# A change to a kernel

A Trainium2 kernel in raw Bass. Each change is traced through the code before it is run; then its result is given, and at the end why.

## The inputs

From the reference program:

~~~python
kernel_name = 'mk_gnn_ffn_d2_gnn_r8_f85f87'
~~~

The reference program's inputs, by name, type and shape:

~~~text
x: float32 [6250, 256]
src: int32 [200000]
dst: int32 [200000]
L0_gnn_W: float32 [256, 8, 32]
L0_gnn_att_src: float32 [8, 32]
L0_gnn_att_dst: float32 [8, 32]
L0_gnn_bias: float32 [256]
L0_ffn_gamma: float32 [256]
L0_ffn_beta: float32 [256]
L0_ffn_Wr: float32 [256, 8]
L0_ffn_br: float32 [8]
L0_ffn_W1: float32 [8, 256, 512]
L0_ffn_b1: float32 [8, 512]
L0_ffn_W2: float32 [8, 512, 256]
L0_ffn_b2: float32 [8, 256]
L1_gnn_W_f: float32 [128, 256]
L1_gnn_W_b: float32 [128, 256]
L1_gnn_bias_param: float32 [256]
L1_ffn_gate_w: float32 [256, 8]
L1_ffn_gate_b: float32 [8]
L1_ffn_w1: float32 [8, 256, 1024]
L1_ffn_b1: float32 [8, 1024]
L1_ffn_w2: float32 [8, 1024, 256]
L1_ffn_b2: float32 [8, 256]
~~~

## The kernel

This version passes the check below. Parts that the changes do not touch are left out, as marked.

~~~python
from contextlib import ExitStack
import concourse.bass as bass
from concourse import mybir
F32 = mybir.dt.float32
BF16 = mybir.dt.bfloat16
I32 = mybir.dt.int32
ALU = mybir.AluOpType
ACT = mybir.ActivationFunctionType
AX = mybir.AxisListType
P = 128
EPS = 1e-5
NEG_BIG = -1.0e38
CH = 16
ZCOLS = 1024
SUB = 2
STEPS = 8
TILES = STEPS * SUB
# ... lines 18 to 26 left out
class Shapes:
    def __init__(self, x, src, gat_W, w1, w2):
        self.N, self.D = x.shape
        self.E = src.shape[0]
        self.H = gat_W.shape[1]
        self.HD = gat_W.shape[2]
# ... lines 33 to 38 left out
        self.HW = self.HD + 1
        self.W = self.H * self.HW + 1
# ... lines 41 to 55 left out
class Core:
    def __init__(self, nc, ctx):
        self.nc, self.ctx = nc, ctx
# ... lines 59 to 68 left out
    def sb(self, ctx, name, shape, dt=F32):
        return ctx.enter_context(self.nc.sbuf_tensor(name, shape, dt))
    def ps(self, ctx, name, shape, dt=F32):
        return ctx.enter_context(self.nc.psum_tensor(name, shape, dt))
# ... lines 73 to 85 left out
class RoundTable:
    def __init__(self, nc, engine, row, depth, lag, top):
        self.nc, self.engine, self.row, self.depth, self.lag, self.top = nc, engine, row, depth, lag, top
        self.at = {}
    def fetch(self, i):
# ... lines 91 to 93 left out
        _, values = self.nc.values_load_multi_w_load_instructions(
            self.row[:, bass.ds(start + skip, n)], engines=(self.engine,), min_val=0, max_val=self.top,
            skip_runtime_bounds_check_because="the table's rows were clamped to their range when they were built")
# ... lines 97 to 126 left out
def setup(k, S, ins, C):
# ... lines 128 to 130 left out
    ch = k.sem("setup_chain")
    tr = k.sem("wfb_transposed")
    with ExitStack() as ctx:
# ... lines 134 to 139 left out
        pt = k.ps(ctx, "wfb_ps", [P, 4, P])
# ... lines 141 to 143 left out
        loads = [
            *[(C.waug[:, t, 0:S.W - 1].rearrange("p (h c) -> p h c", c=S.HW)[:, :, 0:S.HD],
# ... lines 146 to 169 left out
        def _(dve):
            c = Chain(dve, ch)
            dve.wait_ge(io, 3)
            c.mark(dve.tensor_copy(C.iota[:, :], ii[:, :]))
            c.mark(dve.tensor_scalar(C.ident[:, :], tri_i[:, :], 0.0, None, ALU.is_equal))
# ... lines 175 to 181 left out
            for a in range(2):
                for t in range(2):
                    heads = C.waug[:, t, 0:S.W - 1].rearrange("p (h c) -> p h c", c=S.HW)
                    own = heads[:, :, S.HD] if a == 0 else C.waug[:, t, S.W - 1:S.W - 1 + S.H]
                    prod = tmp[:, :].rearrange("p (h d) -> p h d", h=S.H)
                    c.link(dve.tensor_tensor(prod, heads[:, :, 0:S.HD],
                                             att[:, a, :].rearrange("p (h d) -> p h d", h=S.H), ALU.mult))
# ... lines 189 to 192 left out
        def _(pe):
            pe.wait_ge(ch, 7)
            pe.wait_ge(ld, 16 * len(loads))
            for t in range(2):
                for a in range(2):
                    last = pe.transpose(pt[:, 2 * t + a, :], wraw[:, a, t * P:(t + 1) * P], C.ident[:, :])
            last.then_inc(tr, 1)
def project_nodes(k, S, C, tag, x_res, rhs, n_out, out_sb, xn_all=None, load_x=None, affine=None, zeroed=()):
# ... lines 201 to 215 left out
    with ExitStack() as ctx:
# ... lines 217 to 224 left out
        pt = k.ps(ctx, f"{tag}_pt", [P, 2, 512])
        po = k.ps(ctx, f"{tag}_po", [P, 2, 512])
# ... lines 227 to 249 left out
        def _(dve):
            if load_x is not None:
                dve.wait_ge(xl, 1 + 16 * (S.NT // GROUP + 1))
            def group(g, first):
                for r in range(passes):
# ... lines 255 to 268 left out
                    for j in range(GROUP):
# ... lines 270 to 274 left out
                        dve.tensor_scalar(dst, src[j], mv[:, r, j, 0:1], rs[:, r, j:j + 1],
                                          ALU.subtract, ALU.mult).then_inc(ln, 1)
                        if last and affine:
                            dve.wait_ge(ln, at + (head + 3 * j + 1))
                            dve.tensor_tensor(dst, dst, affine[0][:, :], ALU.mult).then_inc(ln, 1)
# ... lines 280 to 309 left out
        def _(pe):
            def group(g, first):
                def transpose(j):
                    pe.wait_ge(ln, g * ops + (before_last + head + (j + 1) * per_row))
                    if j >= 2:
                        pe.wait_ge(tc, g * GROUP + (j - 1))
                    for c in range(2):
                        last = pe.transpose(pt[:, j % 2, c * P:(c + 1) * P], xn[:, j, c * P:(c + 1) * P],
                                            C.ident[:, :])
                    last.then_inc(tp, 1)
# ... lines 320 to 360 left out
def edge_lists(k, S, ins, T):
# ... lines 362 to 369 left out
    ch = k.sem("edge_lists_chain")
    st = k.sem("edge_lists_stored")
    with ExitStack() as ctx:
# ... lines 373 to 408 left out
        def _(sp):
# ... lines 410 to 412 left out
            def rows(dram, a):
                return dram.rearrange("(g p) c -> p g c", p=P)[:, :, a * BLK:(a + 1) * BLK]
            stores = [(4, rows(T.gat, 0), sf[:, :, :]), (5, rows(T.gat, 1), df[:, :, :]),
                      (7, T.hi[:, :], hi[:, :]), (7, T.lo[:, :], lo[:, :]),
                      (10, rows(T.gat, 2), fs[:, :, :]), (10, rows(T.gat, 3), fe[:, :, :]),
                      (10, rows(T.gnn, 0), val[:, :, :]), (10, rows(T.gnn, 1), low[:, :, :])]
            for n, out, data in stores:
                sp.wait_ge(ch, n)
# ... lines 421 to 423 left out
        def _(dve):
            c = Chain(dve, ch)
# ... lines 426 to 434 left out
            dve.wait_ge(ch, 3)
            c.mark(dve.tensor_copy(hi[:, :], flat(hi_i)))
            c.mark(dve.scalar_tensor_tensor(out=lo[:, :], in0=flat(hi_i), scalar=-float(P), in1=flat(si),
                                            op0=ALU.mult, op1=ALU.add))
            c.mark(dve.scalar_tensor_tensor(out=flat(low), in0=flat(hi_i), scalar=-float(P), in1=flat(si),
                                            op0=ALU.mult, op1=ALU.add))
            c.mark(dve.scalar_tensor_tensor(out=val[:, :, :], in0=di[:, :, own], scalar=float(S.NT), in1=hi_i[:, :, :],
                                            op0=ALU.mult, op1=ALU.add))
            dve.tensor_scalar(flat(fs), flat(fs), NEG_BIG, None, ALU.mult)
            c.mark(dve.tensor_scalar(flat(fe), flat(fe), NEG_BIG, None, ALU.mult))
def edge_tables(k, S, C, ins, T):
    nc = k.nc
    NB, NJ, NQ, SG = S.BLOCKS, S.BATCHES, S.SUPER, S.SG
    GS = P // STEPS
    ld = k.sem("block_ends_loaded")
    ch = k.sem("units_chain")
# ... lines 451 to 470 left out
    with ExitStack() as ctx:
# ... lines 472 to 510 left out
        pw = k.ps(ctx, "unit_rows_ps", [P, 4, 512])
        pg = k.ps(ctx, "vrow_ps", [P, 2, NQ])
        px = k.ps(ctx, "step_sources_ps", [P, SUB, P])
        pt = k.ps(ctx, "codes_ps", [P, 2, 4, P])
# ... lines 515 to 571 left out
        def _(dve):
            c = Chain(dve, ch)
# ... lines 574 to 577 left out
            c.link(dve.tensor_tensor(rep[:, 0, :], rep[:, 0, :], rep[:, 1, :], ALU.mult))
            c.link(dve.tensor_scalar(rep[:, 1, :], C.wiota[0:UNITS, 0:1].to_broadcast([UNITS, P]), 0.0, None,
# ... lines 580 to 601 left out
            def place(m, groups, block_of, shared):
                for j in range(groups):
                    c.link(dve.tensor_scalar(cmp[:, :], wide[:, m, 0, :], kn[:, j:j + 1], 0.0, ALU.is_le, ALU.add,
                                             accum_out=block_of[:, j:j + 1]))
                    c.link(dve.tensor_tensor_reduce(out=junk[:, :], in0=cmp[:, :], in1=wide[:, m, 1, :], scale=1.0,
                                                    scalar=0.0, op0=ALU.mult, op1=ALU.add,
# ... lines 608 to 614 left out
            c.link(dve.tensor_scalar(s0[:, :], sw[:, :], float(P), None, ALU.mult))
# ... lines 616 to 621 left out
            c.link(dve.tensor_scalar(gc[:, :], g[:, :], float(S.CODES), None, ALU.mult))
# ... lines 623 to 632 left out
            c.link(dve.tensor_scalar(node[:, :], pg[:, 0, :], float(QUAD), quad[:, 0:1], ALU.mult, ALU.add))
# ... lines 634 to 638 left out
            c.link(dve.scalar_tensor_tensor(out=C.vlocal[:, :], in0=w_f[:, :], scalar=-float(P), in1=node[:, :],
                                            op0=ALU.mult, op1=ALU.add))
        @block.tensor
        def _(pe):
# ... lines 643 to 650 left out
            for j in range(SG):
# ... lines 652 to 654 left out
                for t in range(SUB):
                    last = pe.transpose(px[:, t, :], sr[:, j, 0, t, :], C.ident[:, :])
                last.then_inc(xp, 1)
            for j in range(NJ):
# ... lines 659 to 661 left out
                for a in range(2):
                    for t in range(2):
                        last = pe.transpose(pt[:, j % 2, 2 * a + t, :], vr[:, j, a, t * P:(t + 1) * P], C.ident[:, :])
                last.then_inc(tp, 1)
            pe.wait_ge(gl, 16)
            pe.matmul(pg[:, 0, :], rep[:, 0, :], gT[:, :], start=True, stop=True)
            pe.matmul(pg[:, 1, :], rep[:, 1, :], gT[:, :], start=True, stop=True).then_inc(gv, 1)
        @block.scalar
        def _(act):
            for j in range(SG):
                act.wait_ge(xp, j + 1)
                nc.scalar.copy(sx[:, j, :, :].rearrange("p k t -> p t k"), px[:, :, :]).then_inc(xc, 1)
            for j in range(NJ):
                act.wait_ge(tp, j + 1)
                for a in range(2):
                    last = nc.scalar.copy(co[:, j, a, :].rearrange("p (u t) -> p t u", t=2),
                                          pt[:, j % 2, 2 * a:2 * a + 2, :])
                last.then_inc(tc, 1)
def gat_edges(k, S, C, T, acc):
    nc = k.nc
    H, HD, HW, W, NT = S.H, S.HD, S.HW, S.W, S.NT
    NB = S.BATCH
    RING = 4
    FEATS = W - 1
    TH = TILES * H
    PIECES = 3
    HALF = TILES // 2
    PART = TILES // 4
    CHAIN = 9
    io = k.sem("gat_iota")
    cn = k.sem("gat_constants_ready")
    wt = k.sem("gat_windows_loaded")
    li = k.sems("gat_sources_loaded", RING)
    lg = k.sems("gat_flags_loaded", RING)
    lt = k.sems("gat_targets_loaded", 2)
    ga = k.sems("gat_rows_gathered", RING)
    ot = k.sem("gat_onehot_T_ready")
    tp = k.sem("gat_onehot_turned")
    oc = k.sem("gat_onehot_copied")
    pv = k.sem("gat_dst_terms_ready")
    vr = k.sem("gat_dst_terms_read")
    us = k.sem("gat_src_terms_packed")
    xt = k.sem("gat_src_terms_turned")
    ct = k.sem("gat_tile_totals_ready")
    cm = k.sem("gat_tile_totals_moved")
    cs = k.sem("gat_tile_carries_ready")
    ce = k.sem("gat_tile_carries_moved")
    mx = k.sem("gat_maxima_ready")
    mt = k.sem("gat_maxima_turned")
    eq = k.sem("gat_exponents_ready")
    ex = k.sem("gat_numerators_ready")
    ms = k.sem("gat_messages_ready")
    rp = k.sem("gat_rescale_ready")
    rs = k.sem("gat_window_rescaled")
    sc = k.sem("gat_step_summed")
    ad = k.sem("gat_step_added")
    ch = k.sem("gat_exponent_chain")
    with ExitStack() as ctx:
        tab = k.sb(ctx, "gat_windows", [1, S.SG * P], I32)
        idx = k.sb(ctx, "gat_sources", [P, RING, TILES], I32)
        fl = k.sb(ctx, "gat_flags", [TH, RING, 2, P])
        lst = k.sb(ctx, "gat_least", [H, RING, 2, TILES])
        loc = k.sb(ctx, "gat_targets", [P, 2, TILES * P], BF16)
        g = k.sb(ctx, "gat_rows", [P, RING, TILES, W])
        oT = k.sb(ctx, "gat_onehot_T", [P, TILES, P], BF16)
        o = k.sb(ctx, "gat_onehot", [P, RING, TILES, P])
        id_b = k.sb(ctx, "gat_ident_bf", [P, P], BF16)
        sel_i = k.sb(ctx, "gat_select_int", [P, TILES], I32)
        tsel = k.sb(ctx, "gat_tile_select", [TH, TILES])
        esel = k.sb(ctx, "gat_head_select", [TH, H])
        eselT = k.sb(ctx, "gat_head_select_T", [H, TH])
        minus = k.sb(ctx, "gat_minus_one", [1, FEATS])
        run = k.sb(ctx, "gat_running", [TH, 2, P])
        rhs = k.sb(ctx, "gat_tile_totals", [TH, 2, TILES])
        cb = k.sb(ctx, "gat_tile_carries", [H, 2, 2, TILES + 1])
        pp = k.sb(ctx, "gat_previous", [H, 1])
        car = k.sb(ctx, "gat_carries", [TH, 2])
        junk = k.sb(ctx, "gat_junk", [TH, 2, TILES])
        u = k.sb(ctx, "gat_src_terms", [P, TH])
        v = k.sb(ctx, "gat_dst_terms", [P, TILES, H])
# ... lines 742 to 749 stand in the diff
        po = k.ps(ctx, "gat_sum_ps", [P, 2, 512])
        block = ctx.enter_context(nc.Block())
        A_TOT, A_CAR, A_PREV, A_RES = 0, 2 * TILES, 4 * TILES, 4 * TILES + H
        def until(eng, sem, value):
            if not isinstance(value, int) or value > 0:
                eng.wait_ge(sem, value)
        def rounds(eng, slot, tail):
            for n in range(RING):
                slot(n, 0, n)
            with eng.Fori(1, NB // RING) as i:
                for a in range(RING):
                    slot(i * RING + a, i, RING + a)
            for n in range(NB, NB + tail):
                slot(n, n // RING, n)
        def windows(engine, first, n):
            _, values = nc.values_load_multi_w_load_instructions(
                tab[0:1, bass.ds(first, n)], engines=(engine,), min_val=0, max_val=NT - 1,
                skip_runtime_bounds_check_because="the windows were clamped to their range when they were built")
            return values
        @block.sync
        def _(sp):
            sp.dma_start(tab[:, :], T.window.rearrange("(b k) -> b k", b=1)).then_inc(wt, 16)
            def slot(n, i, a):
                b = a % RING
                if a >= RING:
                    sp.wait_ge(ga[b], i * (16 * TILES))
                    sp.nop(nofuse=True)
                sp.dma_start(idx[:, b, :], T.idx[bass.ds(n, 1), :, :].rearrange("a p t -> p (a t)")).then_inc(li[b], 16)
                if a >= RING:
                    sp.wait_ge(mx, n - (RING - 1))
                    sp.nop(nofuse=True)
                rows = T.flags[bass.ds(n * TILES, TILES), :]
                sp.dma_start(fl[:, b, :, :].rearrange("p a e -> p (a e)"), rows.unsqueeze(1).to_broadcast([TILES, H, 2 * P]))\
                  .then_inc(lg[b], 16)
                sp.dma_start(lst[:, b, :, :], T.least[:, bass.ds(n * TILES, TILES)].partition_broadcast(H)).then_inc(lg[b], 16)
                if a >= 2:
                    sp.wait_ge(ot, n - 1)
                    sp.nop(nofuse=True)
                sp.dma_start(loc[:, b % 2, :], T.local[bass.ds(n * STEPS, STEPS), :].rearrange("k e -> (k e)").partition_broadcast(P))\
                  .then_inc(lt[b % 2], 16)
            rounds(sp, slot, 0)
        @block.gpsimd
        def _(pool):
            pool.iota(sel_i[:, :], pattern=[[H, TILES]], base=0, channel_multiplier=-1).then_inc(io, 1)
            def slot(n, i, a):
                b = a % RING
                pool.wait_ge(li[b], i * 16 + 16)
                pool.nop(nofuse=True)
                if a >= RING:
                    pool.wait_ge(sc, n * STEPS - STEPS * (RING - 1))
                    pool.nop(nofuse=True)
                for t in range(TILES):
                    pool.indirect_dma_start(
                        out=g[:, b, t, :], out_offset=None, in_=T.h[:, :],
                        in_offset=bass.IndirectOffsetOnAxis(ap=idx[:, b, t:t + 1], axis=0)).then_inc(ga[b], 16)
            rounds(pool, slot, 0)
        @block.scalar
        def _(act):
            def src_terms(k, i, a):
                b = a % RING
                act.wait_ge(ga[b], i * (16 * TILES) + 16 * TILES)
                nc.scalar.copy(u[:, :].rearrange("p (t h) -> p t h", h=H),
                               g[:, b, :, 0:FEATS].rearrange("p t (h c) -> p t h c", c=HW)[:, :, :, HD]).then_inc(us, 1)
# ... lines 813 to 818 stand in the diff
            def onehots(n, a):
                b = a % RING
                if a >= RING:
                    act.wait_ge(sc, n * STEPS - STEPS * (RING - 1))
                for c in range(2):
                    act.wait_ge(tp, n * 2 + (c + 1))
                    nc.scalar.copy(o[:, b, c * HALF:(c + 1) * HALF, :], pT[:, c, :, :]).then_inc(oc, 1)
            def slot(n, i, a):
                if 1 <= a <= NB:
                    src_terms(n - 1, i - (1 if a % RING == 0 else 0), a - 1)
                    numerators(n - 1, a - 1)
                if a < NB:
                    onehots(n, a)
            rounds(act, slot, 1)
        @block.vector
        def _(dve):
            dve.wait_ge(io, 1)
            dve.tensor_copy(run[:, 0, 0:TILES], sel_i[:, :]).then_inc(cn, 1)
            dve.memset(cb[:, :, :, :], NEG_BIG).then_inc(cn, 1)
            dve.memset(z[:, :], 0.0).then_inc(cn, 1)
            dve.memset(q[:, :], 0.0).then_inc(cn, 1)
            dve.memset(minus[:, :], -1.0).then_inc(cn, 1)
            dve.tensor_copy(id_b[:, :], C.ident[:, :]).then_inc(cn, 1)
            dve.memset(acc[:, :, :], 0.0).then_inc(cn, 1)
            dve.wait_ge(cn, 7)
            dve.tensor_scalar(tsel[:, :], run[:, 0, 0:TILES], 0.0, None, ALU.is_le).then_inc(cn, 1)
            dve.tensor_scalar(run[:, 1, 0:TILES], run[:, 0, 0:TILES], -float(H), None, ALU.is_gt).then_inc(cn, 1)
            dve.wait_ge(cn, 9)
            dve.tensor_tensor(tsel[:, :], tsel[:, :], run[:, 1, 0:TILES], ALU.mult).then_inc(cn, 1)
            dve.wait_ge(cn, 10)
# ... lines 849 to 862 stand in the diff
            def carries(k, a):
                b, m = a % RING, a % 2
                if not isinstance(k, int) or k > 0:
                    dve.wait_ge(cs, k)
                dve.wait_ge(cm, k + 1)
                old = cb[:, 1 - m, 0, TILES:TILES + 1]
                dve.tensor_copy(cb[:, m, 0, 0:1], old)
                dve.tensor_tensor(pp[:, :], old, fl[0:H, b, 0, 0:1], ALU.add)
                dve.tensor_tensor_scan(cb[:, m, 0, 1:TILES + 1], lst[:, b, 0, :], pH[0:H, A_TOT:A_TOT + TILES], old,
                                       ALU.add, ALU.max)
                dve.tensor_tensor_scan(cb[:, m, 1, 0:TILES][:, ::-1], lst[:, b, 1, ::-1],
                                       pH[0:H, A_TOT + TILES:A_TOT + 2 * TILES][:, ::-1], NEG_BIG,
                                       ALU.add, ALU.max).then_inc(cs, 1)
            def maxima(k, a):
                b = a % RING
                dve.wait_ge(ce, k + 1)
                for n in range(2):
                    dve.tensor_tensor_reduce(out=junk[:, n, :], in0=pH[:, A_CAR + n * TILES:A_CAR + (n + 1) * TILES],
# ... lines 881 to 887 stand in the diff
            def exponents(k, a):
                dve.wait_ge(pv, k + 1)
                dve.tensor_reduce(v[:, :, :], pV[:, :, :, :].rearrange("p t s h -> p t h s"), AX.X, ALU.add).then_inc(vr, 1)
# ... lines 891 to 897 stand in the diff
                                         op0=ALU.mult, op1=ALU.max).then_inc(ch, 1)
                dve.wait_ge(ch, k * CHAIN + 9)
                until(dve, ex, k)
                dve.tensor_tensor(q[:, 0:TH], z[:, 0:TH], z[:, TH:2 * TH], ALU.subtract)
                dve.tensor_tensor(q[0:1, TH:], z[0:1, 2 * TH:], z[0:1, TH:TH + H], ALU.subtract).then_inc(eq, 1)
            def messages(j, a, n):
                b = a % RING
                if n == 0:
# ... lines 906 to 912 stand in the diff
                dve.wait_ge(rp, j + 1)
                until(dve, ad, j * STEPS)
                rows = window(w)[:, 0:FEATS]
                dve.scalar_tensor_tensor(out=rows, in0=pH[:, A_RES:A_RES + FEATS], scalar=1.0, in1=rows,
                                         op0=ALU.add, op1=ALU.mult).then_inc(rs, 1)
            def add(j, s, w):
                dve.wait_ge(sc, j * STEPS + (s + 1))
                if s:
                    dve.wait_ge(ad, j * STEPS + s)
                else:
                    dve.wait_ge(rs, j + 1)
                dve.tensor_tensor(window(w), window(w), po[:, s % 2, 0:W], ALU.add).then_inc(ad, 1)
            def onehots(n, i, a):
                dve.wait_ge(lt[a % 2], (i * 2 + a % RING // 2) * 16 + 16)
                until(dve, tp, n * 2)
                until(dve, pv, n)
                dve.tensor_scalar(oT[:, :, :].rearrange("p t e -> p (t e)"), loc[:, a % 2, :], C.wiota[:, 0:1], None,
                                  ALU.is_equal).then_inc(ot, 1)
            def slot(n, i, a):
                chain, now, tail = 1 <= a <= NB, 2 <= a <= NB + 1, 3 <= a <= NB + 2
                h = STEPS // 2
                if now and tail:
                    w = windows(mybir.EngineType.DVE, (n - 3) * STEPS + h, STEPS)
                elif now:
                    w = [None] * h + list(windows(mybir.EngineType.DVE, (n - 2) * STEPS, h))
                elif tail:
                    w = windows(mybir.EngineType.DVE, (n - 3) * STEPS + h, h)
                if chain:
                    totals(n - 1, i - (1 if a % RING == 0 else 0), a - 1)
                if tail:
                    for s in (h, h + 1):
                        add(n - 3, s, w[s - h])
                if now:
                    messages(n - 2, a - 2, 0)
                if tail:
                    for s in (h + 2, h + 3):
                        add(n - 3, s, w[s - h])
                if chain:
                    carries(n - 1, a - 1)
                if now:
                    messages(n - 2, a - 2, 1)
                if chain:
                    maxima(n - 1, a - 1)
                if now:
                    rescale(n - 2, w[h])
                    messages(n - 2, a - 2, 2)
                    for s in (0, 1):
# ... lines 960 to 976 stand in the diff
                pe.wait_ge(ex, j + 1)
                pe.wait_ge(oc, j * 2 + 1)
                until(pe, rs, j)
                out = pH[:, A_RES:A_RES + FEATS].rearrange("p (h c) -> p h c", c=HW)
                first = o[0:1, a % RING, 0, :]
                pe.matmul(out, first, f[:, a % 2, :].unsqueeze(2).to_broadcast([1, H, HW]), start=True, stop=False)
                pe.matmul(out, first, minus[:, :].rearrange("p (h c) -> p h c", c=HW), start=False, stop=True).then_inc(rp, 1)
# ... lines 984 to 990 stand in the diff
                          start=True, stop=True).then_inc(cm, 1)
            def move_carries(k, a):
                pe.wait_ge(cs, k + 1)
                until(pe, eq, k)
                for n in range(2):
                    pe.matmul(pH[:, A_CAR + n * TILES:A_CAR + (n + 1) * TILES], eselT[:, :],
                              cb[:, a % 2, n, n:n + TILES], start=True, stop=True)
# ... lines 998 to 1004 stand in the diff
                    pe.wait_ge(ms, j * 4 + (s // 2 + 1))
                if s == 0:
                    pe.wait_ge(oc, j * 2 + 2)
                until(pe, ad, j * STEPS + (s - 1))
                for t in range(SUB):
                    last = pe.matmul(po[:, s % 2, 0:W], o[:, b, s * SUB + t, :], g[:, b, s * SUB + t, :],
                                     start=t == 0, stop=t == SUB - 1)
                last.then_inc(sc, 1)
            def dst_terms(n, w):
                pe.wait_ge(ot, n + 1)
                for c in range(2):
                    until(pe, oc, n * 2 + (c - 1))
                    for t in range(HALF):
                        last = pe.transpose(pT[:, c, t, :], oT[:, c * HALF + t, :], id_b[:, :])
                    last.then_inc(tp, 1)
                until(pe, vr, n)
                for t in range(TILES):
                    last = pe.matmul(pV[:, t, :, :].rearrange("p s h -> p (s h)"), oT[:, t, :],
                                     C.adst[:, bass.ds(w[t // SUB], 1), :].rearrange("p a h -> p (a h)"),
                                     start=True, stop=True)
                last.then_inc(pv, 1)
            def slot(n, i, a):
                chain, now, tail = 1 <= a <= NB, 2 <= a <= NB + 1, 3 <= a <= NB + 2
                h = STEPS // 2
                if a < NB:
                    w = windows(mybir.EngineType.PE, n * STEPS, STEPS)
                if now:
                    factors(n - 2, a - 2)
                if chain:
                    turn_terms(n - 1)
                if tail:
                    for s in (h + 2, h + 3):
                        scatter(n - 3, a - 3, s)
                if chain:
                    move_totals(n - 1)
                if now:
                    for s in (0, 1):
                        scatter(n - 2, a - 2, s)
                if chain:
                    move_carries(n - 1, a - 1)
                    turn_maxima(n - 1)
                if now:
                    for s in (2, 3):
                        scatter(n - 2, a - 2, s)
                if a < NB:
                    dst_terms(n, w)
                if now:
                    for s in (h, h + 1):
                        scatter(n - 2, a - 2, s)
            rounds(pe, slot, 3)
def gat_finish(k, S, C, acc, x_res, x_dram):
    nc = k.nc
    NT, H, HD, HW, D = S.NT, S.H, S.HD, S.HW, S.D
    NG = NT // GROUP
    FEATS = S.W - 1
    xm = k.sem("residual_pad_clear")
    xl = k.sems("residual_x_loaded", 2)
    dn = k.sem("gat_denominators_ready")
    ch = k.sem("gat_finish_chain")
    with ExitStack() as ctx:
        den = k.sb(ctx, "gat_den", [P, NT, H])
        x = k.sb(ctx, "gat_residual", [P, 2, GROUP, D])
        y = k.sb(ctx, "gat_out", [P, GROUP, D])
        block = ctx.enter_context(nc.Block())
        last = NG - 1
        @block.gpsimd
        def _(pool):
            pool.memset(x[:, last % 2, GROUP - 1, :], 0.0).then_inc(xm, 1)
        @block.sync
        def _(sp):
            full, tail = rows_of(x_dram, S)
            sp.wait_ge(xm, 1)
            for g in range(NG):
                b = g % 2
                if g >= 2:
                    sp.wait_ge(ch, 3 * (g - 1))
                if g < last:
                    sp.dma_start(x[:, b, :, :], full[:, g * GROUP:(g + 1) * GROUP, :]).then_inc(xl[b], 16)
                else:
                    sp.dma_start(x[:, b, 0:GROUP - 1, :], full[:, g * GROUP:NT - 1, :]).then_inc(xl[b], 16)
                    sp.dma_start(x[0:S.TAIL, b, GROUP - 1, :], tail).then_inc(xl[b], 16)
        @block.vector
        def _(dve):
            heads = acc[:, :, 0:FEATS].rearrange("p n (h c) -> p n h c", c=HW)
            dve.tensor_scalar(C.out_deg[:, :], acc[:, :, FEATS], 1.0, None, ALU.add).then_inc(dn, 1)
            dve.tensor_scalar(den[:, :, :], heads[:, :, :, HD], 1e-16, None, ALU.add).then_inc(dn, 1)
# ... lines 1091 to 1093 left out
            c = Chain(dve, ch)
            for g in range(NG):
                at = slice(g * GROUP, (g + 1) * GROUP)
                shape = [P, GROUP, H, HD]
                c.link(dve.tensor_tensor(y[:, :, :].rearrange("p n (h d) -> p n h d", h=H), heads[:, at, :, 0:HD],
                                         den[:, at, :].unsqueeze(3).to_broadcast(shape), ALU.mult))
                c.link(dve.tensor_tensor(y[:, :, :], y[:, :, :], C.gat_bias[:, :].unsqueeze(1).to_broadcast([P, GROUP, D]),
# ... lines 1101 to 1113 left out
def gnn_split(k, S, C, T, z, x_res, zb3):
    nc = k.nc
    NG, W = S.NT // GROUP, S.D
    rt = k.sem("degree_roots")
    ch = k.sem("split_chain")
# ... lines 1119 to 1124 left out
    with ExitStack() as ctx:
# ... lines 1126 to 1147 left out
        def _(dve):
            c = Chain(dve, ch)
            dve.wait_ge(rt, 2)
            c.link(dve.reciprocal(C.dinv[:, :, :], sd[:, :, :]))
            def halves(out, data, swap, g):
                for a in range(2):
                    part = slice(a * P, (a + 1) * P)
                    last = dve.tensor_tensor(out[:, :, part], data[:, :, part],
                                             C.dinv[:, a ^ swap, at(g)].unsqueeze(2).to_broadcast([P, GROUP, P]), ALU.mult)
# ... lines 1157 to 1172 left out
        def _(pool):
            for g in range(NG):
                x = x_res[:, at(g), :]
                pool.tensor_tensor(x, x, C.gnn_bias[:, :].unsqueeze(1).to_broadcast([P, GROUP, W]), ALU.add).then_inc(xb, 1)
# ... lines 1177 to 1180 left out
        def _(sp):
            for g in range(NG):
                rows = slice(g * GROUP * P, (g + 1) * GROUP * P)
                sp.wait_ge(pc, 3 * g + 3)
                sp.dma_start(T.zf3[rows, :].rearrange("(i p) d -> p i d", p=P),
                             zf3[:, g % 2, :, :, :].rearrange("p i s d -> p i (s d)")).then_inc(zs[g % 2], 16)
                sp.wait_ge(xb, 2 * g + 2)
                sp.dma_start(T.x[rows, :].rearrange("(i p) d -> p i d", p=P), x_res[:, at(g), :]).then_inc(xs, 16)
# ... lines 1189 to 1191 left out
def gnn_dense(k, S, C, T, z, x_res, zb3, acc):
# ... lines 1193 to 1218 left out
    with ExitStack() as ctx:
# ... lines 1220 to 1234 left out
        pb = k.ps(ctx, "build_ps", [P, 2, 512])
        pt = k.ps(ctx, "turn_ps", [P, 2, 1024], BF16)
        py = k.ps(ctx, "back_ps", [P, 512])
        pm = k.ps(ctx, "merge_ps", [P, 512])
        pf = k.ps(ctx, "front_ps", [P, 2, 512])
        block = ctx.enter_context(nc.Block())
        def until(eng, sem, value):
            if not isinstance(value, int) or value > 0:
                eng.wait_ge(sem, value)
# ... lines 1244 to 1273 left out
        def _(dve):
            dve.wait_ge(io, 2)
            dve.tensor_copy(i2[:, :], i2_i[:, :]).then_inc(io, 1)
            dve.tensor_copy(pat[:, :, :], pat_i[:, :, :].rearrange("p h d -> p (h d)").unsqueeze(2)
                            .to_broadcast([P, CW, HITS])).then_inc(io, 1)
            dve.tensor_copy(io_b[:, :, :], C.iota[:, :].unsqueeze(2).to_broadcast([P, P, HITS])).then_inc(io, 1)
            dve.tensor_copy(id_b[:, :], C.ident[:, :]).then_inc(io, 1)
# ... lines 1281 to 1283 left out
            def onehots(q, r, k, c):
# ... lines 1285 to 1287 left out
                until(dve, bu, q * NC + (c + DUO - DUO * SLOTS))
                at = slice(2 * HITS * c, 2 * HITS * (c + DUO))
                for out, table, w, a in ((ol, io_b, P, 1), (oj, pat, CW, 0)):
                    shape = [P, QUADS, w, HITS]
                    last = dve.tensor_tensor(out[:, n, :, :, :],
                                             ct[:, k % SLOTS, a, at].rearrange("p (u t) -> p u t", t=HITS).unsqueeze(2)
                                             .to_broadcast(shape),
                                             table[:, :, :].unsqueeze(1).to_broadcast(shape), ALU.is_equal)
                last.then_inc(oh, 1)
            def add_front(q, k, c):
# ... lines 1298 to 1301 left out
                until(dve, ya, f - (CHUNKS - 1) if k >= 5 else 0)
                dve.tensor_tensor(yfT[:, at:at + CN], yfT[:, at:at + CN], pf[:, n, 0:CN], ALU.add).then_inc(ya, 1)
            def sum_back(q, k):
                n = (k - 1) % 2
                dve.wait_ge(yb, q)
                until(dve, mg, q - 2)
# ... lines 1308 to 1310 left out
            def add_back(q, k):
                w = dve.value_load(C.swin[0:1, bass.ds(q - 2, 1)], min_val=0, max_val=NT - 1)
                dve.wait_ge(mg, q - 1)
                until(dve, md, q - 2)
                rows = acc[:, bass.ds(w, 2), :].rearrange("p a f -> p (a f)")
                dve.tensor_tensor(rows, rows, pm[:, 0:2 * P], ALU.add).then_inc(md, 1)
# ... lines 1317 to 1348 left out
        def _(pe):
            pe.wait_ge(io, 8)
            def build(q, k, c):
# ... lines 1352 to 1354 left out
                until(pe, ae, q * NC + (c - 1))
# ... lines 1356 to 1360 left out
            def back_and_turn(q, k, g):
                if g == 0:
                    pe.wait_ge(ae, q * NC)
                    until(pe, yr, q - 1)
# ... lines 1365 to 1370 left out
                until(pe, te, q * GROUP + (g - 1 - GROUP))
# ... lines 1372 to 1375 left out
            def merge(q, k):
                pe.wait_ge(yr, q - 1)
                until(pe, md, q - 2)
# ... lines 1379 to 1382 left out
            def front(q, r, k, c):
# ... lines 1384 to 1388 left out
                until(pe, ya, q * HALF + ((c - 1) // 2 - 3 * HALF - 1))
# ... lines 1390 to 1406 left out
def gnn_finish(k, S, C, T, z, acc, x_res):
# ... lines 1408 to 1416 left out
    with ExitStack() as ctx:
        yfT = z[:, :, :].rearrange("p n d -> p (n d)")[:, NT * P:2 * NT * P]
        y = k.sb(ctx, "front_scaled_sb", [P, 2, PER, P])
        pt = k.ps(ctx, "front_turn_ps", [P, 2, PER, P])
        block = ctx.enter_context(nc.Block())
        @block.sync
        def _(sp):
            rows = T.x.rearrange("(i p) d -> p i d", p=P)
            for g in range(NT // GROUP):
                at = slice(g * GROUP, (g + 1) * GROUP)
                sp.dma_start(x_res[:, at, :], rows[:, at, :]).then_inc(xl[g], 16)
        @block.tensor
        def _(pe):
            for n, (a, b) in enumerate(parts):
                if n >= 2:
                    pe.wait_ge(fs, n - 1)
                for i in range(a, b):
                    last = pe.transpose(pt[:, n % 2, i - a, :], yfT[:, i * P:(i + 1) * P], C.ident[:, :])
                last.then_inc(tp, 1)
        @block.vector
        def _(dve):
            for n, (a, b) in enumerate(parts):
# ... lines 1439 to 1442 left out
                dve.tensor_tensor(y[:, n % 2, 0:b - a, :], pt[:, n % 2, 0:b - a, :],
                                  C.dinv[:, 1, a:b].unsqueeze(2).to_broadcast(shape), ALU.mult).then_inc(fs, 1)
# ... lines 1445 to 1450 left out
        def _(pool):
            c = Chain(pool, cb)
            for g in range(NT // GROUP):
                at = slice(g * GROUP, (g + 1) * GROUP)
                back = acc[:, at, :]
                c.link(pool.tensor_tensor(back, back, C.dinv[:, 0, at].unsqueeze(2).to_broadcast([P, GROUP, P]), ALU.mult))
# ... lines 1457 to 1459 left out
def route(k, S, C, tag, tok, logits, bias, choices, n_exp, capacity, idx_put, idx_get, weight, gtab):
    nc = k.nc
    NT, X = S.NT, n_exp
    groups = S.G1 if capacity is None else S.G2
    ch = k.sem(f"{tag}_route_chain")
# ... lines 1465 to 1469 left out
    with ExitStack() as ctx:
# ... lines 1471 to 1474 left out
        both = k.sb(ctx, f"{tag}_both", [P, NT, X])
# ... lines 1476 to 1481 left out
        car = k.sb(ctx, f"{tag}_car", [P, X, NT + 1])
# ... lines 1483 to 1491 left out
        pk = k.ps(ctx, f"{tag}_rank_ps", [P, 512])
        pt = k.ps(ctx, f"{tag}_total_ps", [P, 512])
        block = ctx.enter_context(nc.Block())
        grid = [P, NT, X]
        def wide(v):
            return v.unsqueeze(2).to_broadcast(grid)
        def over(v):
            return v.unsqueeze(1).to_broadcast(grid)
        @block.vector
        def _(dve):
            c = Chain(dve, ch)
# ... lines 1503 to 1506 left out
            def first_of(values, m, out):
                c.link(tt(t0[:, :, :], values[:, :, :], wide(m), ALU.is_equal))
                c.link(ts(t0[:, :, :], t0[:, :, :], -float(X), float(X), ALU.mult, ALU.add))
# ... lines 1510 to 1513 left out
            if choices == 2:
                first_of(lg, mx[:, 0, :], mk[:, 0, :, :])
                c.link(dve.tensor_copy(pv[:, :, :], lg[:, :, :]))
                c.link(ts(t0[:, :, :], mk[:, 0, :, :], 2.0 * NEG_BIG, None, ALU.mult))
# ... lines 1518 to 1525 left out
                c.link(tt(weight[:, 1, :], weight[:, 0, :], kp[:, :], ALU.mult))
                c.link(tt(both[:, :, :], mk[:, 0, :, :], mk[:, 1, :, :], ALU.add))
            else:
# ... lines 1529 to 1533 left out
                c.link(tt(pv[:, :, :], pos[:, :, :], wide(dd[:, :]), ALU.mult))
# ... lines 1535 to 1538 left out
            c.link(tt(both[:, :, :], both[:, :, :], wide(valid[:, :]), ALU.mult))
# ... lines 1540 to 1542 left out
            c.link(dve.memset(car[:, :, 0:1], 0.0))
            for e in range(X):
                c.link(dve.tensor_tensor_scan(car[:, e, 1:NT + 1], zero[:, 0:NT], tot[:, e, :], 0.0, ALU.add, ALU.add))
            c.link(tt(pos[:, :, :], pk[:, 0:NT * X].rearrange("p (n x) -> p n x", x=X),
                      car[:, :, 0:NT].rearrange("p x n -> p n x"), ALU.add))
            if capacity is None:
                c.link(ts(ng_i[:, :], car[:, :, NT], float(tok - 1), None, ALU.add))
# ... lines 1550 to 1553 left out
                c.link(ts(base[:, :], base[:, :], float(tok), None, ALU.mult))
                gg = [P, groups, X]
                c.link(tt(gc[:, :, :], gend[:, :].unsqueeze(1).to_broadcast(gg),
                          C.iota[:, 0:groups].unsqueeze(2).to_broadcast(gg), ALU.is_le))
                c.link(dve.tensor_reduce(gw[:, :], gc[:, :, :], AX.X, ALU.add))
                c.link(ts(gtab[0:1, :], gw[0:1, :], float(X - 1), None, ALU.min))
            else:
                c.link(ts(base[:, :], C.iota[:, 0:X], float(groups * tok // X), None, ALU.mult))
            for n in range(choices):
                def chosen(v, out):
                    c.link(tt(t0[:, :, :], mk[:, n, :, :], v, ALU.mult))
# ... lines 1565 to 1569 left out
                else:
                    c.link(ts(kp[:, :], sl[:, :], float(capacity) - 0.5, None, ALU.is_lt))
                    c.link(tt(weight[:, n, :], weight[:, n, :], kp[:, :], ALU.mult))
                    c.link(tt(kp[:, :], kp[:, :], valid[:, :], ALU.mult))
# ... lines 1574 to 1578 left out
                c.link(tt(sl[:, :], sl[:, :], kp[:, :], ALU.mult))
                c.link(tt(idx_put[:, n, :], sl[:, :], dd[:, :], ALU.add))
        @block.scalar
        def _(act):
            act.wait_ge(ex, 1)
            if choices == 2:
                nc.scalar.activation(kp[:, :], dd[:, :], ACT.Exp).then_inc(eo, 1)
            else:
                nc.scalar.activation(pos[:, :, :], pv[:, :, :], ACT.Exp).then_inc(eo, 1)
# ... lines 1588 to 1593 left out
class SourceCount:
    def __init__(self, k, S, C, T, tag, ctx, first, last, out):
        self.S, self.C, self.T, self.out = S, C, T, out
# ... lines 1597 to 1608 left out
        self.pd = k.ps(ctx, f"{tag}_source_counts", [P, S.NT])
# ... lines 1610 to 1613 left out
    def onehots(self, dve):
        dve.memset(self.zz[:, :], 0.0).then_inc(self.tb, 1)
        dve.tensor_copy(self.io[:, :, :], self.C.iota[:, :].unsqueeze(2).to_broadcast([P, P, 2])).then_inc(self.tb, 1)
        dve.wait_ge(self.tb, 2)
        dve.wait_ge(self.ld, 32)
        def step(i, b, t, first):
# ... lines 1620 to 1622 left out
            for out, data, w in ((self.ohl, self.lo, P), (self.ohh, self.hi, self.S.NT)):
                shape = [P, CH // 2, w, 2]
                last = dve.tensor_tensor(out[:, b, :, :, :],
                                         data[:, at].rearrange("p (u t) -> p u t", t=2).unsqueeze(2).to_broadcast(shape),
                                         self.io[:, 0:w, :].unsqueeze(1).to_broadcast(shape), ALU.is_equal)
# ... lines 1628 to 1646 left out
def put_rows(k, S, tag, xn_all, idx_put, choices, buf, zeroed, count=None):
# ... lines 1648 to 1681 left out
def experts(k, S, C, tag, tok, groups, F, func, xb, yb, w1, b1, w2, b2, expert_of):
# ... lines 1683 to 1685 left out
    D = S.D
# ... lines 1687 to 1695 left out
    with ExitStack() as ctx:
# ... lines 1697 to 1704 left out
        px = k.ps(ctx, f"{tag}_turn_ps", [P, 2, 512])
        ph = k.ps(ctx, f"{tag}_hidden_ps", [P, 2, 512])
        py = k.ps(ctx, f"{tag}_out_ps", [P, 2, 512])
# ... lines 1708 to 1729 left out
        def _(pe):
            def turn(i, b, t, first):
# ... lines 1732 to 1734 left out
                for c in range(2):
                    for q in range(Q):
                        last = pe.transpose(px[:, c, q * P:(q + 1) * P], xr[:, b, q, c * P:(c + 1) * P], C.ident[:, :])
# ... lines 1738 to 1782 left out
def take_rows(k, S, tag, idx_get, choices, weight, buf, x_res, guard, out):
    nc = k.nc
    NT, D = S.NT, S.D
    parts = NT // GROUP
    gt = k.sems(f"{tag}_rows_taken", parts)
    ch = k.sem(f"{tag}_take_chain")
    dn = k.sem(f"{tag}_x_ready")
    st = k.sem(f"{tag}_output_stored")
    with ExitStack() as ctx:
# ... lines 1792 to 1805 left out
        def _(dve):
            c = Chain(dve, ch)
# ... lines 1808 to 1812 left out
            for g in range(parts):
                at = slice(g * GROUP, (g + 1) * GROUP)
                dve.wait_ge(gt[g], 16 * GROUP * choices)
                for n in range(choices):
                    v = y[:, n, at, :]
                    c.link(dve.tensor_tensor(v, v, weight[:, n, at].unsqueeze(2).to_broadcast(shape), ALU.mult))
                    if guard:
# ... lines 1820 to 1822 left out
                        for m in range(3):
                            c.link(dve.copy_predicated(v, ok[:, m, :, :], lim[:, m, :].unsqueeze(1).to_broadcast(shape)))
# ... lines 1825 to 1852 left out
def gnn_moe_kernel(nc, ins, out):
    S = Shapes(ins["x"], ins["src"], ins["L0_gnn_W"], ins["L0_ffn_W1"], ins["L1_ffn_w1"])
    NT, D, H = S.NT, S.D, S.H
    with ExitStack() as top:
        k = Core(nc, top)
        C, T = Namespace(), Namespace()
        C.ident = k.sb(top, "ident", [P, P])
        C.ones = k.sb(top, "ones", [P, P])
        C.iota = k.sb(top, "iota", [P, P])
        C.upper = k.sb(top, "upper", [P, P])
        C.lower = k.sb(top, "lower", [P, P])
        C.wiota = k.sb(top, "wiota", [P, NT])
        C.eps = k.sb(top, "eps", [P, 1])
        C.one = k.sb(top, "one", [P, 1])
        C.waug = k.sb(top, "w_aug", [P, 2, D + 2 * H])
        C.wfb = k.sb(top, "w_fb", [P, 2, D])
        C.wr = k.sb(top, "w_router", [P, 2, S.NX1])
        C.wg = k.sb(top, "w_gate", [P, 2, S.NX2])
        C.br = k.sb(top, "b_router", [P, S.NX1])
        C.bg = k.sb(top, "b_gate", [P, S.NX2])
        C.gat_bias = k.sb(top, "gat_bias", [P, D])
        C.gnn_bias = k.sb(top, "gnn_bias", [P, D])
        C.gamma = k.sb(top, "gamma", [P, D])
        C.beta = k.sb(top, "beta", [P, D])
        C.in_deg = k.sb(top, "in_deg", [P, NT])
        C.out_deg = k.sb(top, "out_deg", [P, NT])
        C.dinv = k.sb(top, "inv_root_degrees", [P, 2, NT])
        C.vnode = k.sb(top, "vrow_nodes", [P, S.SUPER], I32)
        C.vlocal = k.sb(top, "vrow_local", [P, S.SUPER])
        C.swin = k.sb(top, "super_window", [1, S.SUPER], I32)
# ... lines 1883 to 1887 left out
        T.idx = k.dram("gat_batch_sources", [S.SG * P // STEPS, P, TILES], I32)
# ... lines 1889 to 1972 left out
~~~

## The check

Each version is built for the chip and then run in the instruction-level simulator with its race detector on. The run must end, and the outputs must be finite and agree with the reference within bounds. A version can fail by a data race, a semaphore race, a deadlock, NaN or inf, wrong values, a read of memory that it has not written, or a refusal by the build. The simulator fills memory that was never written with NaN and refuses most reads of bytes that still belong to an earlier tile.

## Change 1, to the kernel above

~~~diff
--- before.py
+++ after.py
@@ -742,8 +742,9 @@
         z = k.sb(ctx, "gat_sums", [P, 2 * TH + H])
         q = k.sb(ctx, "gat_exponents", [P, TH + H])
         f = k.sb(ctx, "gat_factors", [1, 2, H])
-        pX = k.ps(ctx, "gat_src_terms_ps", [TH, P])
-        pM = k.ps(ctx, "gat_maxima_ps", [P, TH])
+        pXM = k.ps(ctx, "gat_turned_ps", [P, 2, P])
+        pX, pM = pXM[:, 0, :], pXM[:, 1, :]
+        pW = k.ps(ctx, "gat_numerators_ps", [P, TILES, H])
         pV = k.ps(ctx, "gat_dst_terms_ps", [P, TILES, PIECES, H])
         pH = k.ps(ctx, "gat_small_ps", [P, 512])
         pT = k.ps(ctx, "gat_turn_ps", [P, 2, HALF, P], BF16)
@@ -813,6 +814,7 @@
             def numerators(k, a):
                 b = a % RING
                 act.wait_ge(eq, k + 1)
+                nc.scalar.activation(pW[:, :, :].rearrange("p t h -> p (t h)"), q[:, 0:TH], ACT.Exp)
                 nc.scalar.activation(g[:, b, :, 0:FEATS].rearrange("p t (h c) -> p t h c", c=HW)[:, :, :, HD],
                                      q[:, 0:TH].rearrange("p (t h) -> p t h", h=H), ACT.Exp)
                 nc.scalar.activation(f[:, a % 2, :], q[0:1, TH:TH + H], ACT.Exp).then_inc(ex, 1)
@@ -849,14 +851,14 @@
             dve.tensor_reduce(esel[:, :], C.ident[:, :].rearrange("p (t h) -> p h t", h=H), AX.X, ALU.add).then_inc(cn, 1)
             dve.wait_ge(wt, 16)
             dve.wait_ge(cn, 12)
-            dve.tensor_copy(eselT[:, :], pX[0:H, :]).then_inc(cn, 1)
+            dve.tensor_copy(eselT[:, :], pXM[0:H, 0, :]).then_inc(cn, 1)
             dve.wait_ge(cn, 13)
             def totals(k, i, a):
                 b = a % RING
                 dve.wait_ge(lg[b], i * 32 + 32)
                 dve.wait_ge(xt, k + 1)
-                dve.tensor_tensor_scan(run[:, 0, :], fl[:, b, 0, :], pX[:, :], NEG_BIG, ALU.add, ALU.max).then_inc(ch, 1)
-                dve.tensor_tensor_scan(run[:, 1, ::-1], fl[:, b, 1, ::-1], pX[:, ::-1], NEG_BIG, ALU.add, ALU.max).then_inc(ch, 1)
+                dve.tensor_tensor_scan(run[:, 0, :], fl[:, b, 0, :], pX, NEG_BIG, ALU.add, ALU.max).then_inc(ch, 1)
+                dve.tensor_tensor_scan(run[:, 1, ::-1], fl[:, b, 1, ::-1], pXM[:, 0, ::-1], NEG_BIG, ALU.add, ALU.max).then_inc(ch, 1)
                 dve.wait_ge(ch, k * CHAIN + 2)
                 dve.tensor_scalar(rhs[:, 0, :], tsel[:, :], run[:, 0, P - 1:P], None, ALU.mult)
                 dve.tensor_scalar(rhs[:, 1, :], tsel[:, :], run[:, 1, 0:1], None, ALU.mult).then_inc(ct, 1)
@@ -881,7 +883,7 @@
                                              in1=tsel[:, :], scale=1.0, scalar=0.0, op0=ALU.mult, op1=ALU.add,
                                              accum_out=car[:, n:n + 1]).then_inc(ch, 1)
                 dve.wait_ge(ch, k * CHAIN + 4)
-                dve.tensor_tensor_scan(run[:, 0, :], fl[:, b, 0, :], pX[:, :], car[:, 0:1], ALU.add, ALU.max).then_inc(ch, 1)
+                dve.tensor_tensor_scan(run[:, 0, :], fl[:, b, 0, :], pX, car[:, 0:1], ALU.add, ALU.max).then_inc(ch, 1)
                 dve.wait_ge(ch, k * CHAIN + 5)
                 dve.tensor_tensor_scan(run[:, 1, ::-1], fl[:, b, 1, ::-1], run[:, 0, ::-1], car[:, 1:2],
                                        ALU.add, ALU.max).then_inc(mx, 1)
@@ -891,7 +893,7 @@
                 dve.wait_ge(vr, k + 1)
                 dve.wait_ge(mt, k + 1)
                 dve.tensor_tensor(z[:, 0:TH], u[:, :], v[:, :, :].rearrange("p t h -> p (t h)"), ALU.add).then_inc(ch, 1)
-                dve.tensor_tensor(z[:, TH:2 * TH], pM[:, :], v[:, :, :].rearrange("p t h -> p (t h)"), ALU.add).then_inc(ch, 1)
+                dve.tensor_tensor(z[:, TH:2 * TH], pM, v[:, :, :].rearrange("p t h -> p (t h)"), ALU.add).then_inc(ch, 1)
                 dve.tensor_tensor(z[0:1, 2 * TH:], pH[0:1, A_PREV:A_PREV + H], v[0:1, 0, :], ALU.add).then_inc(ch, 1)
                 dve.wait_ge(ch, k * CHAIN + 8)
                 dve.scalar_tensor_tensor(out=z[:, :], in0=z[:, :], scalar=0.2, in1=z[:, :],
@@ -906,7 +908,8 @@
                     dve.wait_ge(ex, j + 1)
                 rows = g[:, b, n * PART:(n + 1) * PART, 0:FEATS].rearrange("p t (h c) -> p t h c", c=HW)
                 dve.tensor_tensor(rows[:, :, :, 0:HD], rows[:, :, :, 0:HD],
-                                  rows[:, :, :, HD:HW].to_broadcast([P, PART, H, HD]), ALU.mult).then_inc(ms, 1)
+                                  pW[:, n * PART:(n + 1) * PART, :].unsqueeze(3).to_broadcast([P, PART, H, HD]),
+                                  ALU.mult).then_inc(ms, 1)
             def window(w):
                 return acc[:, bass.ds(w, 1), :].rearrange("p a c -> p (a c)")
             def rescale(j, w):
@@ -960,17 +963,18 @@
                         add(n - 2, s, w[h + s])
                 if a < NB:
                     onehots(n, i, a)
+                if now:
+                    messages(n - 2, a - 2, 3)
                 if chain:
                     exponents(n - 1, a - 1)
                 if now:
-                    messages(n - 2, a - 2, 3)
                     for s in (2, 3):
                         add(n - 2, s, w[h + s])
             rounds(dve, slot, 3)
         @block.tensor
         def _(pe):
             pe.wait_ge(cn, 11)
-            pe.transpose(pX[0:H, :], esel[:, :], C.ident[:, :]).then_inc(cn, 1)
+            pe.transpose(pXM[0:H, 0, :], esel[:, :], C.ident[:, :]).then_inc(cn, 1)
             pe.wait_ge(cn, 13)
             pe.wait_ge(wt, 16)
             def factors(j, a):
@@ -984,7 +988,8 @@
             def turn_terms(k):
                 pe.wait_ge(us, k + 1)
                 until(pe, mx, k)
-                pe.transpose(pX[:, :], u[:, :], C.ident[:, :]).then_inc(xt, 1)
+                until(pe, eq, k)
+                pe.transpose(pX, u[:, :], C.ident[:, :]).then_inc(xt, 1)
             def move_totals(k):
                 pe.wait_ge(ct, k + 1)
                 pe.matmul(pH[0:H, A_TOT:A_TOT + 2 * TILES], esel[:, :], rhs[:, :, :].rearrange("p a t -> p (a t)"),
@@ -998,7 +1003,7 @@
                 pe.transpose(pH[0:1, A_PREV:A_PREV + H], pp[:, :], C.ident[0:H, 0:H]).then_inc(ce, 1)
             def turn_maxima(k):
                 pe.wait_ge(mx, k + 1)
-                pe.transpose(pM[:, :], run[:, 1, :], C.ident[:, :]).then_inc(mt, 1)
+                pe.transpose(pM, run[:, 1, :], C.ident[:, :]).then_inc(mt, 1)
             def scatter(j, a, s):
                 b = a % RING
                 if s % 2 == 0:
~~~

### Trace

1. Hunks in order.
- Allocation: `pX` and `pM` become the two 512-byte halves of `pXM` [P,2,P]; new PSUM tensor `pW` [P,TILES,H].
- ACT `numerators`: an extra Exp from `q[:, 0:TH]` to `pW`, ahead of the Exp into `g`.
- DVE `eselT`, `totals`, `maxima`, `exponents`: renamed views of `pXM`.
- DVE `messages`: the multiplier moves from column HD of `g` to `pW`.
- DVE `slot`: `messages(n - 2, a - 2, 3)` moves ahead of `exponents(n - 1, a - 1)`.
- PE: renamed transposes; `turn_terms` gains `until(pe, eq, k)`.

2. Shapes. `esel` [TH,H] is reduced from `C.ident` [128,128] split as `(t h)`, so TH = 128; with TILES = 16, H = 8. `pXM[:, 0, :]` is then the old [TH,P] and `pXM[:, 1, :]` the old [P,TH]. `eselT` takes `pXM[0:H, 0, :]`, the same [8,128] region that the PE set-up transpose writes. The reversed read `pXM[:, 0, ::-1]` keeps the shape of `pX[:, ::-1]`. The views agree.

3. PSUM space. `pV` is 16*3*8*4 = 1536 bytes and `pH` 2048; `pT` is 2*8*128*2 = 4096 and `po` 4096. By whole banks the old count is pX 1, pM 1, pV 1, pH 1, pT 2, po 2, which is 8. The new count is pXM 1, pW 1, then the same six: 8. If allocation packed bytes instead, the old `pV` would begin at 1024, and its 96-byte output at t = 10 (1984 to 2080) would straddle a bank in the passing version, so whole banks are the consistent reading. Sixteen KiB is filled exactly, and `pW` has a bank to itself.

4. Can PE writes and DVE reads collide in the shared bank of `pXM`? The Trainium skill's PSUM page says collisions go by bank and quadrant, so disjoint columns do not help. There are four cases.
- PE writes `pM` in `turn_maxima(k)` after `pe.wait_ge(mx, k + 1)`. The last read of `pX` for k is the first scan in `maxima`, counted on `ch` and awaited before the scan that increments `mx`.
- `totals(k+1)` reads `pX` only after `xt` reaches k+2, posted by `turn_terms(k+1)`, later on the PE queue than `turn_maxima(k)`; that page says matmuls complete in program order.
- DVE reads `pM` in `exponents(k)` after `mt` k+1.
- PE writes `pX` in `turn_terms(k+1)` after `until(pe, eq, k+1)`, and `eq` reaches k+1 at the end of `exponents(k)`, past the `pM` read.

Trips: k = 0 has no `eq` wait and no earlier `pM` read; k = 1 needs eq 1, from `exponents(0)`; k = NB-1 needs eq NB-1, from `exponents(NB-2)`. Each is ordered.

5. Could the new `eq` wait deadlock? In PE slot n, `factors(n-2)` comes before `turn_terms(n-1)` and waits `ex` to n-1. ACT posts that only after `act.wait_ge(eq, k + 1)` with k = n-2, so eq is already n-1. In slot 1 there is no `factors`, and k = 0 skips the wait. The wait adds no new edge.

6. Does either half of `pXM` lose data to the other's transpose? A `first_mm` clears status bits over the bank but not data, per the same page. Neither half accumulates, and each is consumed before the other is written, by step 4. Nothing is lost.

7. Who fills `pW` before `messages` reads it? ACT issues the `pW` Exp, the `g` Exp, then the `f` Exp with `then_inc(ex, 1)`. The PSUM page calls ScalarE and VectorE queues strict FIFO. The passing code likewise lets `ex` cover the uncounted `g` Exp, and `eq` the uncounted first `q` write, so in-order completion is the basis used. `messages(j, a, 0)` has `dve.wait_ge(ex, j + 1)`; parts 1 to 3 follow on the same queue. Part n reads tiles 4n to 4n+3, and four parts cover 16.

8. `pW` has one buffer: can `numerators(k)` overwrite it while `messages(k-1, ..., 3)` still reads? In DVE slot n = k+1, the new order runs `messages(n-2, 3)`, which is j = k-1, then `exponents(n-1)`, which is k and ends by raising `eq` to k+1. ACT writes `pW` for k after that value.
- Slot 2: messages(0,3), exponents(1) posts eq 2, numerators(1) writes.
- Middle slot 10: messages(8,3), exponents(9) posts eq 10, numerators(9).
- Slot NB: messages(NB-2,3), exponents(NB-1), numerators(NB-1).
- Slot NB+1: only messages(NB-1), after which no write follows.

With the old order, part 3 would have come after the release. The moved block closes that, and it also keeps the ACT write and the DVE read of that bank apart.

9. Does the move starve anybody? Part 3 carries no wait of its own. `ms` still counts four per j in order, and PE's `ms` waits are met no later than before. `exponents` still waits on `pv`, `vr`'s own increment and `mt`, none of which depends on DVE reaching it earlier than part 3.

10. Values and other readers. `pW` holds exp of the same fp32 `q` as the HD column. The HD column is still written for `scatter`, which sums denominators and reads after `ms`. The extra read of `q` sits ahead of the `ex` increment, and `exponents(k+1)` holds its `q` write with `until(dve, ex, k+1)`.

11. Legality. ScalarE writing fp32 to PSUM is allowed. In `messages` one input is PSUM and the other SBUF; the scans pair SBUF `fl` with PSUM `pX`; the `z` addition pairs `pM` with SBUF `v`. The PSUM page's limit of one PSUM tensor input per VectorE instruction holds. The broadcast on `pW` is [P,4,8,32] with a zero last step, the same shape as before.

12. Weighing. The riskiest new access is the single-buffered `pW` write by ACT against part 3 of the previous batch; it is closed by the reordered `messages(n - 2, a - 2, 3)` ahead of the `eq` increment. The shared `pXM` bank is closed by `mx` and `eq`. No fault is found, so the forecast is that the check passes.

Verdict before the run: it passes the check (chance of passing: 91 in 100).

### Result

The version passed the check. It also gave the right result on a Trainium2 chip.

## Why change 1 passed

A near version failed with a data race:

~~~text
PsumBankConflict: PSUM bank conflict (core 0): Activation WRITE(gat_numerators_ps) and the earlier DVE READ(gat_numerators_ps) both use PSUM bank 1, partitions 0-31, and nothing orders them: the earlier instruction is DVE instruction #414 and engine Activation is only synchronized with DVE instructions through #413.
Prior Instruction I-2516 : DVE TensorTensor out=[dt.float32@gat_rows_set+3180:[[16960, 128], [265, 4], [33, 8], [1, 32]]] in=[dt.float32@gat_rows_set+3180:[[16960, 128], [265, 4], [33, 8], [1, 32]], dt.float32@gat_numerators_ps_set+96:[[256, 128], [1, 32], [0, 32]]] op=AluOpType.mult  update:S[gat_messages_ready]++1
[cut]
~~~

From that version to this one:

~~~diff
--- before.py
+++ after.py
@@ -745,5 +745,5 @@
         pXM = k.ps(ctx, "gat_turned_ps", [P, 2, P])
         pX, pM = pXM[:, 0, :], pXM[:, 1, :]
-        pW = k.ps(ctx, "gat_numerators_ps", [P, 2, TILES, H])
+        pW = k.ps(ctx, "gat_numerators_ps", [P, TILES, H])
         pV = k.ps(ctx, "gat_dst_terms_ps", [P, TILES, PIECES, H])
         pH = k.ps(ctx, "gat_small_ps", [P, 512])
@@ -815,5 +815,5 @@
                 b = a % RING
                 act.wait_ge(eq, k + 1)
-                nc.scalar.activation(pW[:, a % 2, :, :].rearrange("p t h -> p (t h)"), q[:, 0:TH], ACT.Exp)
+                nc.scalar.activation(pW[:, :, :].rearrange("p t h -> p (t h)"), q[:, 0:TH], ACT.Exp)
                 nc.scalar.activation(g[:, b, :, 0:FEATS].rearrange("p t (h c) -> p t h c", c=HW)[:, :, :, HD],
                                      q[:, 0:TH].rearrange("p (t h) -> p t h", h=H), ACT.Exp)
@@ -909,5 +909,5 @@
                 rows = g[:, b, n * PART:(n + 1) * PART, 0:FEATS].rearrange("p t (h c) -> p t h c", c=HW)
                 dve.tensor_tensor(rows[:, :, :, 0:HD], rows[:, :, :, 0:HD],
-                                  pW[:, a % 2, n * PART:(n + 1) * PART, :].unsqueeze(3).to_broadcast([P, PART, H, HD]),
+                                  pW[:, n * PART:(n + 1) * PART, :].unsqueeze(3).to_broadcast([P, PART, H, HD]),
                                   ALU.mult).then_inc(ms, 1)
             def window(w):
@@ -964,8 +964,9 @@
                 if a < NB:
                     onehots(n, i, a)
+                if now:
+                    messages(n - 2, a - 2, 3)
                 if chain:
                     exponents(n - 1, a - 1)
                 if now:
-                    messages(n - 2, a - 2, 3)
                     for s in (2, 3):
                         add(n - 2, s, w[h + s])
@@ -988,4 +989,5 @@
                 pe.wait_ge(us, k + 1)
                 until(pe, mx, k)
+                until(pe, eq, k)
                 pe.transpose(pX, u[:, :], C.ident[:, :]).then_inc(xt, 1)
             def move_totals(k):
~~~

The riskiest place is `pW`, one buffer in one bank. ACT refills it for batch k while DVE may still multiply the last quarter of batch k-1. ACT's guard is `act.wait_ge(eq, k + 1)`, raised by the last line of `exponents(k)`. The version holds because `messages(n - 2, a - 2, 3)` now precedes `exponents(n - 1, a - 1)` on the DVE queue, so `eq` follows the last read.

The near version ran them in the other order and gave `pW` two halves. Its message shows a DVE read at `gat_numerators_ps_set+96`: element 96 is 3 * 4 * 8, so part 3 of half 0. That read is #414, and ACT was synchronized only through #413, likely the instruction that raises `eq`. The write it met was then likely the other half: [P,2,16,8] fp32 is 1024 bytes per partition, so both halves share a 2 KiB bank.

The deciding rule is in the message and in the PSUM page of the Trainium skill: accesses of two engines conflict by bank and quadrant, even at disjoint bytes. Double buffering inside one bank therefore gave no protection; the order of the calls does, and it lets a single buffer suffice.

The trace in hindsight. The forecast was right. Step 8 decided it: batch k-1's part 3 comes before the `eq` increment that releases batch k's write, checked at slots 2, 10, NB and NB+1. It also said that the old order would put part 3 after the release, which the near version's message bears out.

Step 3 inferred allocation by whole banks; the accepted build and the message's "PSUM bank 1" for `pW`, behind `pXM`, agree with it. Step 7 took in-order completion on ACT as its basis, because only the third Exp carries `ex`; the pass agrees with it in the simulator, and the right chip result is consistent with it without proving it.

To carry over. When an operand moves into PSUM and another engine refills it, check that the releasing increment follows the last read of the whole bank, not only of the same half. Two halves in one bank that share a quadrant are not separate buffers across engines.
